# First raw Bass version of the graph-convolution residual LayerNorm: in-place symmetrised adjacency, split-fp16 Laplacian matmul, pipelined row-tile loop

A Trainium2 kernel in raw Bass, reviewed for correctness before it was run.

## The reference

~~~python
import numpy as np
import jax
import jax.numpy as jnp
def _softmax(x, axis=-1):
    return jax.nn.softmax(x, axis=axis)
def _gelu(x):
    return jax.nn.gelu(x, approximate=True)
def _silu(x):
    return jax.nn.silu(x)
def _sigmoid(x):
    return jax.nn.sigmoid(x)
def _layernorm(x, axis=-1, eps=1e-05):
    m = jnp.mean(x, axis=axis, keepdims=True)
    v = jnp.var(x, axis=axis, keepdims=True)
    return (x - m) / jnp.sqrt(v + eps)
def _scatter_add(tgt, idx, src, axis=0):
    return tgt.at[idx].add(src)
def _segment_sum(src, seg, n):
    return jax.ops.segment_sum(src, seg, n)
kernel_name = 'mk_adj_resnorm_d1_adj_r2_f5d0a5'
def setup_inputs(seed: int=0):
    np.random.seed(seed)
    _w = jnp.asarray
    def _rec_inputs():
        import jax
        import jax.numpy as jnp
        _gk = jax.random.key(seed)
        x = 7.22e-05 + 1 * jax.random.normal(jax.random.fold_in(_gk, 1), (8, 2048, 128), jnp.float32)
        _a = jax.random.bernoulli(jax.random.fold_in(_gk, 2), 0.00195312, (2048, 2048))
        _a = jnp.logical_or(_a, jnp.swapaxes(_a, -1, -2))
        _a = jnp.logical_or(_a, jnp.eye(2048, dtype=bool))
        _af = _a.astype(jnp.float32)
        _af = _af * jax.random.uniform(jax.random.fold_in(_gk, 3), (2048, 2048), jnp.float32, 0.05, 0.119748)
        adj = _af
        return (x, adj)
    x, adj = _rec_inputs()
    def _L0_gnn_setup():
        import jax, jax.numpy as jnp
        import numpy as np
        B, N, F_IN, F_OUT = (8, 2048, 128, 128)
        key = jax.random.key(seed)
        k1, k2, k3 = jax.random.split(key, 3)
        H = jax.random.normal(k1, (B, N, F_IN), dtype=jnp.float32)
        W = jax.random.normal(k2, (F_IN, F_OUT), dtype=jnp.float32) * (1.0 / np.sqrt(F_IN))
        A = jax.random.normal(k3, (N, N), dtype=jnp.float32) * (1.414 * np.sqrt(2.0 / (N + N)))
        return {'H': H, 'W': W, 'A': A}
    _L0_gnn_all = _L0_gnn_setup()
    _L0_gnn_in = {k: v for k, v in _L0_gnn_all.items() if k in ('W',)}
    del _L0_gnn_all
    return {'x': x, 'adj': adj, 'L0_gnn_W': _L0_gnn_in['W']}
def reference(x, adj, L0_gnn_W):
    import jax
    import jax.numpy as jnp
    def _L0_gnn_ref(H, W, A):
        import jax, jax.numpy as jnp
        import numpy as np
        B, N, F_IN, F_OUT = (8, 2048, 128, 128)
        HW = jnp.einsum('bnf,fo->bno', H, W)
        A_norm = jax.nn.relu((A + A.T) * 0.5)
        D = jnp.sum(A_norm, axis=1)
        D_safe = jnp.where(D > 0, D, 1.0)
        d_inv_sqrt = jnp.where(D > 0, D_safe ** (-0.5), 0.0)
        DAD = d_inv_sqrt[:, None] * A_norm * d_inv_sqrt[None, :]
        L_norm = jnp.eye(N, dtype=H.dtype) - DAD
        out = jnp.einsum('nm,bmo->bno', L_norm, HW)
        return jax.nn.relu(out)
    x = _layernorm(x + _L0_gnn_ref(x, L0_gnn_W, adj), axis=-1)
    return x
_drawn_inputs = setup_inputs
def setup_inputs(seed=0):
    import zlib
    import numpy as np
    out = dict(_drawn_inputs(seed))
    spreads = {}
    factors = {}
    for name, (base, spread) in spreads.items():
        noise = np.random.default_rng([zlib.crc32(name.encode()), seed]).standard_normal(out[name].shape)
        drawn = base * np.exp(spread * noise) if base else spread * noise
        out[name] = jnp.asarray(drawn.astype(out[name].dtype))
    for name, factor in factors.items():
        out[name] = (out[name] * factor).astype(out[name].dtype)
    return out
~~~

## The kernel

A first version; none has passed the check yet.

The kernel keeps the whole adjacency and all of x on chip. It symmetrises the adjacency in place with PE transposes, takes row sums during the relu, and turns x into G = xW, overwriting x with an fp16 high/low pair. The main loop scales one block column of the adjacency at a time, splits it in place into fp16 high/low and accumulates three fp16 products per block in PSUM. The identity part of the Laplacian is added from G directly. Relu, residual and LayerNorm then run across VectorE, GpSimd and ScalarE, with hand-written semaphores between all engines.

~~~python
from contextlib import ExitStack
import concourse.bass as bass
from concourse import mybir
F32 = mybir.dt.float32
F16 = mybir.dt.float16
ALU = mybir.AluOpType
ACT = mybir.ActivationFunctionType
AX = mybir.AxisListType
RMAX = bass.bass_isa.ReduceOp.max
P = 128
CH = 4
L_SCALE = 2.0 ** 15
G_TOP = 2.0 ** 14
TINY = 1e-37
EPS = 1e-5
def stage1_steps(B, T):
    shells = [[("a", k, j, min(j + CH, T)) for j in range(k, T, CH)] for k in range(T)]
    batches = [[("x", b * (T // CH) + c) for c in range(T // CH)] for b in range(B)]
    steps = batches[0] + batches[1]
    for k in range(T):
        steps += shells[k]
        if k + 2 < B:
            steps += batches[k + 2]
    return steps
def gnn_resnorm(nc, x, adj, W, out):
    B, N, F = x.shape
    T = N // P
    C = T // CH
    H = 2
    BH = B // H
    assert F == P and BH * F == 512 and T % CH == 0
    NG = B * C
    steps = stage1_steps(B, T)
    a_steps = [s for s in steps if s[0] == "a"]
    last_a = {s[1]: i + 1 for i, s in enumerate(a_steps)}
    NA = len(a_steps)
    x_t = x.rearrange("b (t p) f -> b p t f", p=P)
    x_n = x.rearrange("b (t p) f -> p b t f", p=P)
    out_n = out.rearrange("b (t p) f -> p b t f", p=P)
    adj_t = adj.rearrange("(t p) c -> p t c", p=P)
    with ExitStack() as ctx:
        def sb(name, shape, dt=F32):
            return ctx.enter_context(nc.sbuf_tensor(name, shape, dt))
        def sem(name):
            return ctx.enter_context(nc.semaphore(name))
        S = sb("S", [P, T, N])
        X = sb("X", [P, B, T * F])
        S16 = S[:, :, :].bitcast(F16).rearrange("p t (n s c) -> p t n s c", s=2, c=P)
        X32 = X[:, :, :].rearrange("p b (t f) -> p b t f", f=F)
        G16 = X[:, :, :].bitcast(F16).rearrange("p b (t s f) -> p b t s f", s=2, f=F)
        Wsb = sb("Wsb", [P, F])
        ident = sb("ident", [P, P])
        work = sb("work", [P, 2, CH * P])
        scaled = sb("scaled", [P, 2, CH, P])
        xo = sb("xo", [P, H, BH, F])
        xmax = sb("xmax", [P, B])
        xall = sb("xall", [P, B])
        bound = sb("bound", [P, B])
        gscale = sb("gscale", [P, B])
        gback = sb("gback", [P, B])
        wbound = sb("wbound", [P, 2])
        rowsum = sb("rowsum", [P, T])
        rowsafe = sb("rowsafe", [P, T])
        mhalf = sb("mhalf", [P, T])
        dinv = sb("dinv", [P, T])
        dneg = sb("dneg", [P, T])
        stats = sb("stats", [P, H, BH, 6])
        pairsum = sb("pairsum", [P, H, BH, 2])
        meandiff = sb("meandiff", [P, H, BH])
        diffsq = sb("diffsq", [P, H, BH])
        vareps = sb("vareps", [P, H, BH])
        rstd = sb("rstd", [P, H, BH])
        shift = sb("shift", [P, H, BH])
        bank = [ctx.enter_context(nc.psum_tensor(f"bank{i}", [P, 512], F32)) for i in range(4)]
        high = ctx.enter_context(nc.psum_tensor("high", [P, 4 * 512], F32))
        xT_ps = [high[:, 0:512], high[:, 512:1024]]
        G_ps = [high[:, 1024:1536], high[:, 1536:2048]]
        dB = high
        acc = [bank[0], bank[1]]
        x_in = [sem(f"x_in{b}") for b in range(B)]
        shell_in = [sem(f"shell_in{k}") for k in range(T)]
        w_in = sem("w_in")
        consts = sem("consts")
        absw = sem("absw")
        wsum = sem("wsum")
        wb_ready = sem("wb_ready")
        xmax_ready = sem("xmax_ready")
        xall_ready = sem("xall_ready")
        bound_ready = sem("bound_ready")
        gscale_ready = sem("gscale_ready")
        gback_ready = sem("gback_ready")
        xT_ready = sem("xT_ready")
        xT_copied = sem("xT_copied")
        g_ready = sem("g_ready")
        ghi_done = sem("ghi_done")
        glo_done = sem("glo_done")
        at_ready = sem("at_ready")
        adds_done = sem("adds_done")
        row_done = sem("row_done")
        rs_chain = sem("rs_chain")
        d_ready = sem("d_ready")
        dB_ready = sem("dB_ready")
        scaled_ready = sem("scaled_ready")
        shi_done = sem("shi_done")
        slo_done = sem("slo_done")
        acc_ready = sem("acc_ready")
        acc_read = [sem(f"acc_read{h}") for h in range(H)]
        t_lo = sem("t_lo")
        branch_ready = sem("branch_ready")
        xo_in = [sem(f"xo_in{h}") for h in range(H)]
        r_ready = sem("r_ready")
        stats_done = sem("stats_done")
        pairs_done = sem("pairs_done")
        var_ready = sem("var_ready")
        ve_done = sem("ve_done")
        rstd_done = sem("rstd_done")
        shift_ready = sem("shift_ready")
        out_ready = sem("out_ready")
        stored = [sem(f"stored{h}") for h in range(H)]
        block = ctx.enter_context(nc.Block())
        @block.sync
        def _(sp):
            sp.dma_start(X32[:, 0], x_t[0]).then_inc(x_in[0], 16)
            sp.dma_start(Wsb[:, :], W).then_inc(w_in, 16)
            sp.dma_start(X32[:, 1], x_t[1]).then_inc(x_in[1], 16)
            for k in range(T):
                sp.dma_start(S[:, k, k * P:], adj_t[:, k, k * P:]).then_inc(shell_in[k], 16)
                if k + 1 < T:
                    sp.dma_start(S[:, k + 1:, k * P:(k + 1) * P],
                                 adj_t[:, k + 1:, k * P:(k + 1) * P]).then_inc(shell_in[k], 16)
                if k + 2 < B:
                    sp.dma_start(X32[:, k + 2], x_t[k + 2]).then_inc(x_in[k + 2], 16)
            for h in range(H):
                sp.dma_start(xo[:, h], x_n[:, h * BH:(h + 1) * BH, 0]).then_inc(xo_in[h], 16)
            def store(n, h):
                sp.wait_ge(out_ready, H * n + h + 1)
                sp.dma_start(out_n[:, h * BH:(h + 1) * BH, bass.ds(n, 1)].rearrange("p b t f -> p b (t f)"),
                             xo[:, h]).then_inc(stored[h], 16)
            with sp.Fori(0, T - 1) as n:
                for h in range(H):
                    store(n, h)
                for h in range(H):
                    sp.wait_ge(stored[h], 16 * n + 16)
                    sp.dma_start(xo[:, h], x_n[:, h * BH:(h + 1) * BH, bass.ds(n + 1, 1)].rearrange("p b t f -> p b (t f)"))\
                      .then_inc(xo_in[h], 16)
            for h in range(H):
                store(T - 1, h)
            for h in range(H):
                sp.wait_ge(stored[h], 16 * T)
        @block.gpsimd
        def _(pool):
            pool.memset(ident[:, :], 0.0).then_inc(consts, 1)
            pool.memset(scaled[:, 0, 0, :], 1.0).then_inc(consts, 1)
            pool.memset(mhalf[:, :], -0.5).then_inc(consts, 1)
            pool.wait_ge(consts, 1)
            pool.affine_select(out=ident[:, :], in_=ident[:, :], compare_op=ALU.not_equal, fill=1.0,
                               base=0, pattern=[[-1, P]], channel_multiplier=1).then_inc(consts, 1)
            for b in range(B):
                pool.wait_ge(xmax_ready, b + 1)
                pool.partition_all_reduce(xall[:, b:b + 1], xmax[:, b:b + 1], P, RMAX).then_inc(xall_ready, 1)
                pool.wait_ge(xall_ready, b + 1)
                if b == 0:
                    pool.wait_ge(wb_ready, 1)
                pool.tensor_scalar(bound[:, b:b + 1], xall[:, b:b + 1], wbound[:, 1:2], TINY,
                                   ALU.mult, ALU.max).then_inc(bound_ready, 1)
            pool.wait_ge(bound_ready, B)
            pool.tensor_scalar(gback[:, :], bound[:, :], 1.0 / L_SCALE, 0.0, ALU.mult, ALU.add)\
                .then_inc(gback_ready, 1)
            pool.wait_ge(row_done, T)
            pool.tensor_scalar(rowsafe[:, :], rowsum[:, :], TINY, 1.0, ALU.max, ALU.mult).then_inc(rs_chain, 1)
            pool.wait_ge(rs_chain, 1)
            pool.wait_ge(consts, 4)
            pool.tensor_tensor(dinv[:, :], rowsafe[:, :], mhalf[:, :], ALU.pow).then_inc(d_ready, 1)
            pool.wait_ge(d_ready, 1)
            pool.tensor_scalar(dneg[:, :], dinv[:, :], -L_SCALE, 0.0, ALU.mult, ALU.add).then_inc(d_ready, 1)
            with pool.Fori(0, T) as n:
                for h in range(H):
                    pool.wait_ge(branch_ready, n * H + h + 1)
                    pool.wait_ge(xo_in[h], n * 16 + 16)
                    xr = xo[:, h].rearrange("p b f -> p (b f)")
                    pool.tensor_tensor(xr, work[:, h, :], xr, ALU.add).then_inc(r_ready, 1)
                    pool.wait_ge(var_ready, n * H + h + 1)
                    pool.tensor_tensor(rstd[:, h, :], vareps[:, h, :], mhalf[:, 0:BH], ALU.pow)\
                        .then_inc(rstd_done, 1)
        @block.scalar
        def _(act):
            def x_transposed(g):
                act.wait_ge(xT_ready, g + 1)
                if g >= 2:
                    act.wait_ge(g_ready, g - 1)
                act.copy(work[:, g % 2, :], xT_ps[g % 2]).then_inc(xT_copied, 1)
            def g_hi(g):
                b, c = divmod(g, C)
                act.wait_ge(g_ready, g + 1)
                act.wait_ge(gscale_ready, b + 1)
                act.activation(G16[:, b, c * CH:(c + 1) * CH, 0, :],
                               G_ps[g % 2].rearrange("p (t f) -> p t f", f=F),
                               ACT.Copy, scale=gscale[:, b:b + 1]).then_inc(ghi_done, 1)
            for step in steps:
                if step[0] == "x":
                    g = step[1]
                    x_transposed(g)
                    if g >= 1:
                        g_hi(g - 1)
                    if g == NG - 1:
                        g_hi(g)
                else:
                    _, k, _, j1 = step
                    if j1 == T:
                        act.wait_ge(adds_done, last_a[k])
                        act.activation(S[:, k, :], S[:, k, :], ACT.Relu,
                                       accum_out=rowsum[:, k:k + 1]).then_inc(row_done, 1)
            def s_hi(n, c):
                act.wait_ge(scaled_ready, n * C + c + 1)
                act.copy(S16[:, c * CH:(c + 1) * CH, bass.ds(n, 1), 0, :].rearrange("p t n c -> p t (n c)"),
                         scaled[:, c % 2]).then_inc(shi_done, 1)
            def normalize(n, h):
                act.wait_ge(shift_ready, n * H + h + 1)
                for b in range(BH):
                    last = act.activation(xo[:, h, b, :], xo[:, h, b, :], ACT.Identity,
                                          scale=rstd[:, h, b:b + 1], bias=shift[:, h, b:b + 1])
                last.then_inc(out_ready, 1)
            for c in range(C):
                s_hi(0, c)
            with act.Fori(0, T - 1) as n:
                for c in range(C):
                    s_hi(n + 1, c)
                for h in range(H):
                    normalize(n, h)
            for h in range(H):
                normalize(T - 1, h)
        @block.vector
        def _(dve):
            dve.wait_ge(w_in, 16)
            dve.scalar_tensor_tensor(out=scaled[:, 0, 1, :], in0=Wsb[:, :], scalar=-1.0, in1=Wsb[:, :],
                                     op0=ALU.mult, op1=ALU.max).then_inc(absw, 1)
            dve.wait_ge(wsum, 1)
            dve.tensor_reduce(wbound[:, 0:1], G_ps[1][:, 0:F], AX.X, ALU.max).then_inc(absw, 1)
            dve.wait_ge(absw, 2)
            dve.tensor_scalar(wbound[:, 1:2], wbound[:, 0:1], 1.0 / G_TOP, None, ALU.mult).then_inc(wb_ready, 1)
            def x_absmax(b):
                dve.wait_ge(x_in[b], 16)
                dve.tensor_reduce(xmax[:, b:b + 1], X[:, b, :], AX.X, ALU.max,
                                  apply_absolute_value=True).then_inc(xmax_ready, 1)
            def g_scale(b):
                dve.wait_ge(bound_ready, b + 1)
                dve.reciprocal(gscale[:, b:b + 1], bound[:, b:b + 1]).then_inc(gscale_ready, 1)
            def g_lo(g):
                b, c = divmod(g, C)
                dve.wait_ge(ghi_done, g + 1)
                dve.wait_ge(gscale_ready, b + 1)
                dve.scalar_tensor_tensor(out=G16[:, b, c * CH:(c + 1) * CH, 1, :],
                                         in0=G_ps[g % 2].rearrange("p (t f) -> p t f", f=F),
                                         scalar=gscale[:, b:b + 1],
                                         in1=G16[:, b, c * CH:(c + 1) * CH, 0, :],
                                         op0=ALU.mult, op1=ALU.subtract).then_inc(glo_done, 1)
            x_absmax(0)
            na = 0
            for step in steps:
                if step[0] == "x":
                    g = step[1]
                    if g % C == 0:
                        b = g // C
                        if b + 1 < B:
                            x_absmax(b + 1)
                    if g >= 1:
                        if (g - 1) % C == 0:
                            g_scale((g - 1) // C)
                        g_lo(g - 1)
                    if g == NG - 1:
                        g_lo(g)
                else:
                    _, k, j0, j1 = step
                    pair = 2 * (na % 2)
                    na += 1
                    dve.wait_ge(at_ready, na)
                    row = S[:, k, j0 * P:j1 * P]
                    last = dve.tensor_tensor(row, row, bank[pair][:, 0:(j1 - j0) * P], ALU.add)
                    i0 = max(j0, k + 1)
                    if i0 < j1:
                        col = S[:, i0:j1, k * P:(k + 1) * P]
                        last = dve.tensor_tensor(
                            col, col, bank[pair + 1][:, (i0 - j0) * P:(j1 - j0) * P]
                            .rearrange("p (t c) -> p t c", c=P), ALU.add)
                    last.then_inc(adds_done, 1)
            def s_scale(n, c, first):
                if c >= 2 or not first:
                    dve.wait_ge(slo_done, n * C + (c - 1))
                for i in range(CH):
                    m = c * CH + i
                    last = dve.scalar_tensor_tensor(out=scaled[:, c % 2, i, :], in0=S[:, m, bass.ts(n, P)],
                                                    scalar=dneg[:, m:m + 1], in1=dB[:, bass.ts(n, P)],
                                                    op0=ALU.mult, op1=ALU.mult)
                last.then_inc(scaled_ready, 1)
            def s_lo(n, c):
                dve.wait_ge(shi_done, n * C + c + 1)
                tiles = S16[:, c * CH:(c + 1) * CH, bass.ds(n, 1), :, :].rearrange("p t n s c -> p t (n s) c")
                dve.tensor_tensor(tiles[:, :, 1, :], scaled[:, c % 2], tiles[:, :, 0, :], ALU.subtract)\
                   .then_inc(slo_done, 1)
            def s_split(n, first=False):
                for c in range(C):
                    s_scale(n, c, first)
                    if c:
                        s_lo(n, c - 1)
                s_lo(n, C - 1)
            def finish(n, h):
                i = n * H + h
                t = work[:, h, :]
                tb = t.rearrange("p (b f) -> p b f", f=F)
                Gn = G16[:, h * BH:(h + 1) * BH, bass.ds(n, 1), :, :].rearrange("p b t s f -> p b (t s) f")
                dve.wait_ge(acc_ready, i + 1)
                dve.scalar_tensor_tensor(out=tb, in0=Gn[:, :, 0, :], scalar=L_SCALE,
                                         in1=acc[h][:, :].rearrange("p (b f) -> p b f", f=F),
                                         op0=ALU.mult, op1=ALU.add).then_inc(acc_read[h], 1)
                dve.wait_ge(acc_read[h], n + 1)
                dve.scalar_tensor_tensor(out=tb, in0=Gn[:, :, 1, :], scalar=L_SCALE, in1=tb,
                                         op0=ALU.mult, op1=ALU.add).then_inc(t_lo, 1)
                dve.wait_ge(t_lo, i + 1)
                back = gback[:, h * BH:(h + 1) * BH].rearrange("p (b o) -> p b o", o=1).broadcast_to([P, BH, F])
                dve.scalar_tensor_tensor(out=tb, in0=tb, scalar=0.0, in1=back,
                                         op0=ALU.max, op1=ALU.mult).then_inc(branch_ready, 1)
                dve.wait_ge(r_ready, i + 1)
                for b in range(BH):
                    last = dve.bn_stats(stats[:, h, b, :], xo[:, h, b, :])
                last.then_inc(stats_done, 1)
                dve.wait_ge(stats_done, i + 1)
                dve.tensor_tensor(pairsum[:, h], stats[:, h, :, 1:3], stats[:, h, :, 4:6], ALU.add)
                dve.tensor_tensor(meandiff[:, h, :], stats[:, h, :, 1], stats[:, h, :, 4], ALU.subtract)\
                   .then_inc(pairs_done, 1)
                dve.wait_ge(pairs_done, i + 1)
                dve.scalar_tensor_tensor(out=diffsq[:, h, :], in0=meandiff[:, h, :], scalar=0.25,
                                         in1=meandiff[:, h, :], op0=ALU.mult, op1=ALU.mult)
                dve.tensor_scalar(vareps[:, h, :], pairsum[:, h, :, 1], 1.0 / F, EPS, ALU.mult, ALU.add)\
                   .then_inc(ve_done, 1)
                dve.wait_ge(ve_done, i + 1)
                dve.tensor_tensor(vareps[:, h, :], vareps[:, h, :], diffsq[:, h, :], ALU.add)\
                   .then_inc(var_ready, 1)
                dve.wait_ge(rstd_done, i + 1)
                dve.scalar_tensor_tensor(out=shift[:, h, :], in0=pairsum[:, h, :, 0], scalar=-0.5,
                                         in1=rstd[:, h, :], op0=ALU.mult, op1=ALU.mult).then_inc(shift_ready, 1)
            dve.wait_ge(d_ready, 2)
            dve.wait_ge(dB_ready, 1)
            dve.wait_ge(gback_ready, 1)
            s_split(0, first=True)
            with dve.Fori(0, T - 1) as n:
                s_split(n + 1)
                for h in range(H):
                    finish(n, h)
            for h in range(H):
                finish(T - 1, h)
        @block.tensor
        def _(pe):
            pe.wait_ge(consts, 4)
            pe.wait_ge(absw, 1)
            pe.matmul(G_ps[1][:, 0:F], scaled[:, 0, 0, :], scaled[:, 0, 1, :], start=True, stop=True)\
              .then_inc(wsum, 1)
            def x_transposes(g):
                b, c = divmod(g, C)
                if c == 0:
                    pe.wait_ge(x_in[b], 16)
                if g >= 2:
                    pe.wait_ge(xT_copied, g - 1)
                for i in range(CH):
                    last = pe.transpose(xT_ps[g % 2][:, i * P:(i + 1) * P], X32[:, b, c * CH + i, :], ident[:, :])
                last.then_inc(xT_ready, 1)
            def x_times_w(g):
                pe.wait_ge(xT_copied, g + 1)
                if g == 1:
                    pe.wait_ge(wb_ready, 1)
                if g >= 2:
                    pe.wait_ge(glo_done, g - 1)
                for i in range(CH):
                    last = pe.matmul(G_ps[g % 2][:, i * F:(i + 1) * F], work[:, g % 2, i * P:(i + 1) * P],
                                     Wsb[:, :], start=True, stop=True)
                last.then_inc(g_ready, 1)
            na = 0
            for step in steps:
                if step[0] == "x":
                    g = step[1]
                    x_transposes(g)
                    if g >= 1:
                        x_times_w(g - 1)
                    if g == NG - 1:
                        x_times_w(g)
                else:
                    _, k, j0, j1 = step
                    pair = 2 * (na % 2)
                    if j0 == k:
                        pe.wait_ge(shell_in[k], 32 if k + 1 < T else 16)
                    if na >= 2:
                        pe.wait_ge(adds_done, na - 1)
                    na += 1
                    for j in range(j0, j1):
                        at = slice((j - j0) * P, (j - j0 + 1) * P)
                        last = pe.transpose(bank[pair][:, at], S[:, j, k * P:(k + 1) * P], ident[:, :])
                        if j > k:
                            last = pe.transpose(bank[pair + 1][:, at], S[:, k, j * P:(j + 1) * P], ident[:, :])
                    last.then_inc(at_ready, 1)
            pe.wait_ge(d_ready, 1)
            pe.wait_ge(glo_done, NG)
            for n in range(T):
                last = pe.transpose(dB[:, n * P:(n + 1) * P], dinv[:, n:n + 1].broadcast_to([P, P]), ident[:, :])
            last.then_inc(dB_ready, 1)
            pe.wait_ge(adds_done, NA)
            with pe.Fori(0, T) as n:
                for h in range(H):
                    pe.wait_ge(acc_read[h], n)
                    for m in range(T):
                        if h == 0 and m % CH == 0:
                            pe.wait_ge(slo_done, n * C + (m // CH + 1))
                        Lm = S16[:, m, bass.ds(n, 1), :, :].rearrange("p n s c -> p (n s) c")
                        Gm = G16[:, h * BH:(h + 1) * BH, m, :, :]
                        for i, (ls, gs) in enumerate(((0, 0), (0, 1), (1, 0))):
                            last = pe.matmul(acc[h][:, :], Lm[:, ls, :], Gm[:, :, gs, :],
                                             start=(m == 0 and i == 0), stop=(m == T - 1 and i == 2))
                    last.then_inc(acc_ready, 1)
def kernel(x, adj, L0_gnn_W):
    import numpy as np
    import concourse.bacc as bacc
    from concourse.bass_utils import run_bass_kernel_spmd
    nc = bacc.Bacc("TRN2", target_bir_lowering=False, num_devices=1)
    arrays, aps = {}, []
    for name, a in (("x", x), ("adj", adj), ("W", L0_gnn_W)):
        a = np.ascontiguousarray(a)
        arrays[f"in_{name}"] = a
        aps.append(nc.dram_tensor(f"in_{name}", a.shape, mybir.dt.from_np(a.dtype), kind="ExternalInput").ap())
    out = nc.dram_tensor("out", x.shape, F32, kind="ExternalOutput").ap()
    gnn_resnorm(nc, *aps, out)
    result = run_bass_kernel_spmd(nc, [arrays], core_ids=[0])
    return result.results[0]["out"]
~~~

## The check

The check is the build for the chip, then a run in the instruction-level simulator with its race detector on. The run must end, and the outputs must be finite and agree with the reference within bounds. The ways it can end:

A. it passes
B. a data race: two accesses to the same memory (SBUF, PSUM or DRAM) that nothing orders, a PSUM bank conflict among them
C. a semaphore race: a wait that different increments can meet, or an increment or clear that is not ordered with a wait and can change what the wait sees
D. deadlock or hang: instructions wait on each other for ever, whether the build finds the cycle, the simulator stops, or the run times out
E. NaN or inf turns up in an output or on the way
F. wrong values: finite, but they differ from the reference by more than the check allows
G. a read of memory that was never written or still holds another tile's data, or an access out of bounds
H. the build refuses the kernel: no space, an operand or instruction that the hardware rules do not allow, or a check of the builder such as low-precision accumulation
I. the chip stops the program with an error

## The review, before the run

**Space.** `S` takes 128 KiB and `X` 64 KiB per partition. `work`, `scaled` and `xo` take 4 KiB each, and the rest is about 2 KiB. The total is about 210,850 bytes against about 208 KiB usable (the Trainium skill, "SBUF — State Buffer"), so it fits with roughly 2 KiB spare. PSUM is exactly eight banks: four `bank` tensors plus `high`.

**Stage 1, x path.**
- `xT_ps[g % 2]` is rewritten after `xT_copied >= g-1`, so copy g-2 is done.
- `work[:, g % 2]` is rewritten after `g_ready >= g-1`.
- `G_ps[g % 2]` is rewritten after `glo_done >= g-1`, and glo follows ghi, so ACT and DVE never share that bank.
- The `wsum` use of `G_ps[1]` is closed by the `g == 1` wait on `wb_ready`.
- `G16` overwrites the same x tile. The transposes are done (`xT_ready`), and the absmax is done through `xmax_ready`, `bound_ready` and `gscale_ready`.

**Stage 1, adjacency.**
- `shell_in[k]` is awaited at 32 (16 for the last shell), the full sum of its DMAs.
- Pair reuse waits `adds_done >= na-1`, so step na-2 has finished.
- Shell k touches only blocks (k, j>=k) and (j>k, k), each once. Both transposes of a pair precede both adds.
- In `bank[pair+1]` the unwritten diagonal slot is skipped by `i0 = max(j0, k + 1)`.
- Relu of row k waits `last_a[k]`. By then every column add from earlier shells is done, and later shells never touch that row.

**Handover.** `dB` covers all four `high` banks and is written after `glo_done >= NG`. `acc` reuses banks 0 and 1 after `adds_done >= NA`. `scaled[:, 0]` held the ones and |W|; DVE has already waited on `wsum`.

**Main loop.**
- `scaled[:, c % 2]` is reused after `slo_done >= n*C + c - 1`. For n=1, c=0 that is 3, which is exactly the low split of chunk 2 in trip 0.
- PE needs `n*C + m//CH + 1`. DVE runs `s_split(n+1)` before `finish(n)`, so trip n's blocks exist before PE needs them and there is no cycle.
- `acc[h]` is rewritten at `acc_read[h] >= n`; the two halves sit in separate banks.
- `xo[h]` goes load, pool add, bn_stats, normalise, store, `stored[h] >= 16n+16`, next load. `shift` and `rstd` of trip n-1 are protected through that same chain (`out_ready`, `stored`, `xo_in`, `r_ready`).
- Final counts match: `stored[h]` reaches 16·T, and `out_ready` reaches 32.

**Same-engine read after write.** Each has a wait, among them `absw`, `gscale_ready`, `acc_read`, `t_lo`, `stats_done`, `pairs_done`, `ve_done`, `rs_chain`, `d_ready`. Where only the last of a group increments, the engine completes in order. Each compute semaphore has one producing engine, so no wait can be met by a foreign increment.

**Numerics.** Dropping the 0.5 cancels in DAD. Entries of DAD are at most 1, so the scaled value is at most 32768, below the fp16 limit. |G| is at most 2^14 by the column-sum bound. Dropping low×low costs about 2^-22. Variance is (M2e+M2o)/F + (me-mo)²/4, right if bn_stats yields count, mean and M2 for each half. The diagonal keeps every degree positive.

**Operand rules.** No DVE op has two PSUM inputs, GpSimd touches no PSUM, transposes are fp32 to fp32, and each matmul stays in one bank.

**Least trusted.** The builder's acceptance of unusual forms deserves the least trust:
- `"p t n c -> p t (n c)"` merges a size-1 dynamic dim whose stride does not match;
- `acc[h][:, :]` is 2-D against a 3-D moving operand;
- the stationary operand has a zero step in `dinv[...].broadcast_to([P, P])`;
- `ALU.pow` runs in a Pool `tensor_tensor`;
- many register-addressed operands sit in one loop body.

Each is sound arithmetically; nothing shown forbids them.

Chances: A 0.64, B 0.06, C 0.03, D 0.03, E 0.02, F 0.06, G 0.02, H 0.13, I 0.01.

Forecast: A

## The result

The version passed the check.

## Why

The build accepted the kernel, the run ended with the race detector on, and the outputs agreed with the reference. The run shows only the total. The orderings below are read from the code, and every slip named is not run.

**In-place split of `S`.** `S16` views the same bytes as `S`, and its block n (2 × 128 fp16) covers exactly the 128 fp32 of block column n. DVE reads the fp32 block in `s_scale` before `scaled_ready`. ACT waits `act.wait_ge(scaled_ready, n * C + c + 1)` before it writes the high half, and DVE writes the low half only after `shi_done`. PE waits `slo_done` at `n * C + (m // CH + 1)`, which covers both halves. Because DVE writes each low half after ACT's high half, one semaphore serves both engines' writes. Had PE waited on `shi_done` instead, it could have read an unwritten low half.

**The two `scaled` buffers.** Chunk c of column n has global index 4n+c and reuses the buffer of index 4n+c-2. That chunk is finished when `slo_done` is 4n+c-1, which is what the code waits for. At n=1, c=0 the number is 3. ACT's read of that buffer is already closed by the `shi_done` wait that DVE passes in the earlier `s_lo`; a wait one lower would leave DVE's own read in that `s_lo` without a wait before the overwrite.

**Handover from stage 1.** The relu writes rows of `S` on ACT, and `s_scale` reads them on DVE. The chain is `row_done` at T, then Pool, then `dve.wait_ge(d_ready, 2)`. `dB` takes over the banks of `xT_ps` and `G_ps`. `pe.wait_ge(glo_done, NG)` closes the `G_ps` readers, and PE's earlier `xT_copied` waits close the ACT copies.

**Symmetrising.** Both transposes of a block pair precede `at_ready`, and both adds follow it. Had the row add been allowed before the second transpose, `S[:, k, j]` would already have held the sum, and the column block would have been wrong. A step that starts on the diagonal does not write the diagonal slot of `bank[pair + 1]`, and `i0 = max(j0, k + 1)` keeps that step from reading it.

**Accumulators.** `pe.wait_ge(acc_read[h], n)` holds trip n until the drain of trip n-1, with one semaphore and one bank per half. `start` is set once per group.

**`xo`.** Load, add, statistics, normalise, store and reload form one chain through `stored[h]` at `16 * n + 16`. Each half has its own DMA semaphores, and at most one load and one store per half are in flight.

**Numbers.** `S` holds A + Aᵀ without the 0.5. The row sums double as well, so the factor cancels in DAD. Each degree is at least any entry of its row, so DAD is at most 1 and the scaled block at most 2^15. With `L_SCALE` at 2^16, an entry of 1 would exceed fp16's largest value, 65504. G divided by `bound` stays within 2^14, because `bound` is max|x| times the largest column sum of |W|, divided by `G_TOP`. `gback` undoes both scales after the relu, which commutes with a positive factor.

**Not settled.** One pass on one set of inputs does not give the margin to the error bound. Nor does it show which of the waits are indispensable.

## On a chip

The Trainium skill, "VectorE: DVE Perf Modes", warns that high-rate semaphore increments from one engine can deadlock another on trn2 and that kernels with dense on-completion increments from several engines should space them, and this loop increments from every compute engine on each trip; a simulator pass does not exclude that. Whether the chip's fp32 matmuls, transposes and Pool power give the simulator's digits is not shown by anything above.

## The review in hindsight

The forecast was right. What decided it was working the reuse counts out with real numbers, as in "For n=1, c=0 that is 3, which is exactly the low split of chunk 2 in trip 0", and following the `xo` chain through DMA and four engines until it closed.

Two links were left unspoken. The handover paragraph never names the path from the relu on ACT to `s_scale` on DVE (`row_done`, Pool, `d_ready`), although every ordering of that full rewrite of `S` before its next reader runs through `row_done` and Pool (DVE's wait on `dB_ready`, by way of PE, is a second path behind them). The absence of a cycle in stage 1 was not argued either. It rests on PE, ACT and DVE all walking the same `steps` list with each wait met by work of the same step or an earlier one, on Pool's loop over `b` following DVE's `x_absmax` calls, which precede the matching `g_scale`, and on the SP loads of x and the adjacency waiting on nothing.

The least trust went to the builder's acceptance of unusual operand forms, with 0.13 on H. The build took all of them. Nothing in the code or the skill pages counted against those forms, so this was honest uncertainty about a tool rather than a fault in the reading.

## What to carry to other kernels

When a buffer is overwritten in place by a narrower format, check that the view covers exactly the bytes already consumed, that the consumer waits on the last writer of the pair, and that this writer is itself ordered after the other. For a buffer reused every second chunk across loop trips, number the chunks globally and compare each wait with the count at which the previous user finishes, including the first chunk of the second trip. Check that DMAs in flight together have one semaphore per slot, not one per stream, or that the wait is for the full sum of all the DMAs that share one, as with `shell_in[k]` at 32, since the Trainium skill, "DMA: Bandwidth & Descriptors", says that only the full increment means the data has landed.
